# A change to a kernel

A Trainium2 kernel in raw Bass. Each change is traced through the code before it is run; then its result is given, and at the end why.

## The reference

~~~python
import numpy as np
import jax
import jax.numpy as jnp
def _softmax(x, axis=-1):
    return jax.nn.softmax(x, axis=axis)
def _gelu(x):
    return jax.nn.gelu(x, approximate=True)
def _silu(x):
    return jax.nn.silu(x)
def _sigmoid(x):
    return jax.nn.sigmoid(x)
def _layernorm(x, axis=-1, eps=1e-05):
    m = jnp.mean(x, axis=axis, keepdims=True)
    v = jnp.var(x, axis=axis, keepdims=True)
    return (x - m) / jnp.sqrt(v + eps)
def _scatter_add(tgt, idx, src, axis=0):
    return tgt.at[idx].add(src)
def _segment_sum(src, seg, n):
    return jax.ops.segment_sum(src, seg, n)
kernel_name = 'mk_prb_d1_jaxref_r8_9ae71d'
def setup_inputs(seed: int=0):
    np.random.seed(seed)
    _w = jnp.asarray
    def _L0_attn_setup():
        import jax, jax.numpy as jnp
        import numpy as np
        IN_DIM = 128
        OUT_DIM = 128
        key = jax.random.key(seed)
        ks = jax.random.split(key, 7)
        B, S = (4, 256)
        x = jax.random.normal(ks[0], (B, S, IN_DIM), dtype=jnp.float32)
        s = 1.0 / np.sqrt(IN_DIM)
        Wk = jax.random.uniform(ks[1], (OUT_DIM, IN_DIM), minval=-s, maxval=s, dtype=jnp.float32)
        Wq = jax.random.uniform(ks[2], (OUT_DIM, IN_DIM), minval=-s, maxval=s, dtype=jnp.float32)
        Wv = jax.random.uniform(ks[3], (OUT_DIM, IN_DIM), minval=-s, maxval=s, dtype=jnp.float32)
        bk = jax.random.uniform(ks[4], (OUT_DIM,), minval=-s, maxval=s, dtype=jnp.float32)
        bq = jax.random.uniform(ks[5], (OUT_DIM,), minval=-s, maxval=s, dtype=jnp.float32)
        bv = jax.random.uniform(ks[6], (OUT_DIM,), minval=-s, maxval=s, dtype=jnp.float32)
        return {'x': x, 'Wk': Wk, 'bk': bk, 'Wq': Wq, 'bq': bq, 'Wv': Wv, 'bv': bv}
    _L0_attn_in = _L0_attn_setup()
    def _L0_ffn_setup():
        import jax, jax.numpy as jnp
        import numpy as np
        D_MODEL = 128
        D_HIDDEN = 512
        NUM_BANKS = 16
        NUM_SELECTED = 2
        key = jax.random.key(seed)
        ks = jax.random.split(key, 7)
        s = 0.02
        return {'tensor': jax.random.normal(ks[0], (4, 128, D_MODEL), dtype=jnp.float32), 'Wr': jax.random.normal(ks[1], (D_MODEL, NUM_BANKS), dtype=jnp.float32) * s, 'br': jnp.zeros((NUM_BANKS,), dtype=jnp.float32), 'W1': jax.random.normal(ks[2], (NUM_BANKS, D_MODEL, D_HIDDEN), dtype=jnp.float32) * s, 'b1': jnp.zeros((NUM_BANKS, D_HIDDEN), dtype=jnp.float32), 'W2': jax.random.normal(ks[3], (NUM_BANKS, D_HIDDEN, D_MODEL), dtype=jnp.float32) * s, 'b2': jnp.zeros((NUM_BANKS, D_MODEL), dtype=jnp.float32)}
    _L0_ffn_in = _L0_ffn_setup()
    _d = {'L0_attn_x': _L0_attn_in['x'], 'L0_attn_Wk': _L0_attn_in['Wk'], 'L0_attn_bk': _L0_attn_in['bk'], 'L0_attn_Wq': _L0_attn_in['Wq'], 'L0_attn_bq': _L0_attn_in['bq'], 'L0_attn_Wv': _L0_attn_in['Wv'], 'L0_attn_bv': _L0_attn_in['bv'], 'L0_ffn_Wr': _L0_ffn_in['Wr'], 'L0_ffn_br': _L0_ffn_in['br'], 'L0_ffn_W1': _L0_ffn_in['W1'], 'L0_ffn_b1': _L0_ffn_in['b1'], 'L0_ffn_W2': _L0_ffn_in['W2'], 'L0_ffn_b2': _L0_ffn_in['b2']}
    _x0 = _d['L0_attn_x']
    _d['L0_attn_x'] = jax.random.normal(jax.random.fold_in(jax.random.key(seed), 1), (2, 1024, 128), dtype=_x0.dtype)
    del _x0
    return _d
def reference(L0_attn_x, L0_attn_Wk, L0_attn_bk, L0_attn_Wq, L0_attn_bq, L0_attn_Wv, L0_attn_bv, L0_ffn_Wr, L0_ffn_br, L0_ffn_W1, L0_ffn_b1, L0_ffn_W2, L0_ffn_b2):
    def _L0_attn_ref(x, Wk, bk, Wq, bq, Wv, bv):
        import jax, jax.numpy as jnp
        import numpy as np
        IN_DIM = 128
        OUT_DIM = 128
        k = jnp.einsum('bsi,oi->bso', x, Wk) + bk
        q = jnp.einsum('bsi,oi->bso', x, Wq) + bq
        v = jnp.einsum('bsi,oi->bso', x, Wv) + bv
        d = k.shape[-1]
        scores = jnp.einsum('bqd,bkd->bqk', q, k) * d ** (-0.5)
        S = x.shape[1]
        causal = jnp.tril(jnp.ones((S, S), dtype=bool))
        scores = jnp.where(causal, scores, -jnp.inf)
        attn = jax.nn.softmax(scores, axis=-1)
        return jnp.einsum('bqk,bkd->bqd', attn, v)
    def _L0_ffn_ref(tensor, Wr, br, W1, b1, W2, b2):
        import jax, jax.numpy as jnp
        import numpy as np
        D_MODEL = 128
        D_HIDDEN = 512
        NUM_BANKS = 16
        NUM_SELECTED = 2
        logits = jnp.einsum('bsd,de->bse', tensor, Wr) + br
        probs = jax.nn.softmax(logits, axis=-1)
        topv, topi = jax.lax.top_k(probs, NUM_SELECTED)
        gate = jnp.sum(jax.nn.one_hot(topi, NUM_BANKS, dtype=tensor.dtype) * topv[..., None], axis=-2)
        h = jax.nn.relu(jnp.einsum('bsd,edh->bseh', tensor, W1) + b1)
        y = jnp.einsum('bseh,ehm->bsem', h, W2) + b2
        out = jnp.einsum('bse,bsem->bsm', gate, y)
        return out
    x = L0_attn_x
    xn = _layernorm(x, axis=-1)
    x = x + _L0_attn_ref(xn, L0_attn_Wk, L0_attn_bk, L0_attn_Wq, L0_attn_bq, L0_attn_Wv, L0_attn_bv) + _L0_ffn_ref(xn, L0_ffn_Wr, L0_ffn_br, L0_ffn_W1, L0_ffn_b1, L0_ffn_W2, L0_ffn_b2)
    return x
_drawn_inputs = setup_inputs
def setup_inputs(seed=0):
    import zlib
    import numpy as np
    out = dict(_drawn_inputs(seed))
    spreads = {'L0_ffn_br': (0.0, 0.617), 'L0_ffn_b1': (0.0, 0.8), 'L0_ffn_b2': (0.0, 0.621)}
    factors = {'L0_attn_bk': 64.0,
     'L0_attn_bq': 30.672,
     'L0_ffn_Wr': 3.811,
     'L0_ffn_W1': 7.095,
     'L0_ffn_W2': 5.466,
     'L0_attn_Wq': 3.09}
    for name, (base, spread) in spreads.items():
        noise = np.random.default_rng([zlib.crc32(name.encode()), seed]).standard_normal(out[name].shape)
        drawn = base * np.exp(spread * noise) if base else spread * noise
        out[name] = jnp.asarray(drawn.astype(out[name].dtype))
    for name, factor in factors.items():
        out[name] = (out[name] * factor).astype(out[name].dtype)
    return out
~~~

## The kernel

This version passes the check below. Parts that the changes do not touch are left out, as marked.

~~~python
from contextlib import ExitStack
import concourse.bass as bass
from concourse import mybir
ALU = mybir.AluOpType
ACT = mybir.ActivationFunctionType
AX = mybir.AxisListType
F32 = mybir.dt.float32
F16 = mybir.dt.float16
I32 = mybir.dt.int32
P = 128
HUGE = 3.0e38
def attention_and_top2_experts(nc, x, Wk, bk, Wq, bq, Wv, bv, Wr, br, W1, b1, W2, b2, out):
    B, S, D = x.shape
    E = Wr.shape[1]
    HID = W1.shape[2]
    K = 2
    NT = B * S // P
    TB = S // P
    NCH = HID // P
    TILES = K * NT + E - 1
    EPS = 1e-5
    SCALE = float(D) ** -0.5
    G = 4
    NG = NT // G
    assert D == P and HID == NCH * P
    ROW = 2 * D + 4
# ... lines 27 to 31 left out
    RAW = 6
    WG = 2
    NST, NHB, NYB = 6, 3, 4
    XG = 12
# ... lines 36 to 41 stand in the diff
        def sb(name, shape, dt):
            return ctx.enter_context(nc.sbuf_tensor(name, shape, dt))
        def sem(name):
            return ctx.enter_context(nc.semaphore(name))
        xin = sb("xin", [P, NT, D], F32)
        xn = sb("xn", [P, NT, D], F32)
        xT = sb("xT", [P, NT * P], F32)
        qT = sb("qT", [P, NT * P], F32)
        kT = sb("kT", [P, NT * P], F32)
# ... lines 51 to 57 stand in the diff
        bvb = sb("bvb", [P, D], F32)
        b1rows = sb("b1rows", [P, HID], F32)
        b1parts = sb("b1parts", [P, HID], F16)
# ... lines 61 to 66 left out
        ident16 = sb("ident16", [P, P], F16)
        causal = sb("causal", [P, P], F32)
        before = sb("before", [P, P], F16)
        ones16 = sb("ones16", [P, P], F16)
        ones = sb("ones", [P, P], F32)
        tileno = sb("tileno", [P, TILES + 1], F32)
        scratch_i = sb("scratch_i", [P, TILES + 1], I32)
        blank = sb("blank", [P, ROW], F16)
        chosen = sb("chosen", [P, E, NT], F16)
        best = sb("best", [P, K, NT], F32)
# ... lines 77 to 83 stand in the diff
        slotrow = sb("slotrow", [P, K, NT], I32)
        cnt = sb("cnt", [P, E], I32)
        ntile = sb("ntile", [P, E], I32)
# ... lines 87 to 105 left out
        slot_space = sb("slot_space", [P, TILES * ROW], F16)
        slots = slot_space[:, :].rearrange("p (t c) -> p t c", t=TILES)
        rows = slot_space[:, 0:K * NT * ROW].rearrange("p (k t c) -> p k t c", k=K, t=NT)
# ... lines 109 to 111 left out
        ybuf = space[:, stage_w:stage_w + ybuf_w].bitcast(F32).rearrange("p (s d) -> p s d", s=NYB)
# ... lines 113 to 121 left out
        wqkvT = early(3 * D).rearrange("p (n d) -> p n d", n=3)
# ... lines 123 to 125 left out
        lg, lg2, hit, ex, incl, pos = (per_expert() for _ in range(6))
        oh = early(K * E * NT).rearrange("p (k e t) -> p k e t", k=K, e=E)
# ... lines 128 to 136 stand in the diff
            "p (k t c) -> p k t c", k=K, t=NT)
        wts_f = wts[:, :, :].rearrange("p e c -> p (e c)").bitcast(F32).rearrange("p (e c) -> p e c", e=E)
        stage_f = space[:, 0:stage_w].bitcast(F32).rearrange(
            "p (s c) -> p s c", s=NST)
        wts_i = wts[:, :, :].rearrange("p e c -> p (e c)").bitcast(I32).rearrange("p (e c) -> p e c", e=E)
        stage_i = space[:, 0:stage_w].bitcast(I32).rearrange("p (s c) -> p s c", s=NST)
        pS = [ctx.enter_context(nc.psum_tensor(f"pS{n}", [P, 1024], F32)) for n in range(2)]
        pT = [ctx.enter_context(nc.psum_tensor(f"pT{n}", [P, 512], F32)) for n in range(2)]
        pO = [ctx.enter_context(nc.psum_tensor(f"pO{n}", [P, 512], F32)) for n in range(2)]
# ... lines 146 to 154 left out
        blank_sent = sem("blank_sent")
        rows_sent = sem("rows_sent")
        slots_in = [sem(f"slots_in{n}") for n in range(NXG)]
        staged = [sem(f"staged{n}") for n in range(NST)]
        y_sent = [sem(f"y_sent{n}") for n in range(NYB)]
# ... lines 160 to 180 left out
        gap_done = sem("gap_done")
        ex_done = sem("ex_done")
# ... lines 183 to 199 left out
        pt_act = sem("pt_act")
        pt_dve = sem("pt_dve")
        o_done = sem("o_done")
        o_read = sem("o_read")
        xs_done = sem("xs_done")
        xs_copied = sem("xs_copied")
        l1_done = sem("l1_done")
        hi_done = sem("hi_done")
# ... lines 208 to 213 stand in the diff
        slots_v = slots_dram.rearrange("(p t) c -> p t c", p=P)
        pairs_v = pairs_dram.rearrange("(t p k) d -> p t k d", p=P, k=K)
# ... lines 216 to 219 left out
        def low_part(e):
            return wts[:, e, 0:4 * HID].rearrange("p (w a h) -> p w a h", w=2, a=2)[:, :, 1, :]
# ... lines 222 to 229 stand in the diff
        HIGH_LATE = {1: (14,), 3: (15,)}
        LOW_LATE = {1: (10,), 3: (11,), 5: (12,), 7: (13,), 9: (14,), 11: (15,)}
        def sums_bank(g):
            return pO[[t for t in SCALES if g in SCALES[t]][0] % 2]
        @block.sync
        def _(sp):
            def load_x(g):
                sp.dma_start(xin[:, G * g:G * g + G, :], x_v[:, G * g:G * g + G, :]).then_inc(x_in[g], 16)
            load_x(0)
            load_x(1)
            sp.dma_start(wr[:, :], Wr).then_inc(router_in, 16)
            load_x(2)
            sp.dma_start(brb[:, :], br.rearrange("(a e) -> a e", a=1).broadcast_to([P, E])).then_inc(router_in, 16)
            load_x(3)
            for n, w in enumerate((Wq, Wk, Wv)):
                sp.dma_start(wqkv[:, n, :], w).then_inc(proj_in, 16)
            sp.dma_start(bqk[:, 0:1], bq.rearrange("(p a) -> p a", a=1)).then_inc(proj_in, 16)
            sp.dma_start(bqk[:, 1:2], bk.rearrange("(p a) -> p a", a=1)).then_inc(proj_in, 16)
            def load_weights(n):
                if 2 * n >= RAW:
                    sp.wait_ge(wlo_done, 2 * n - RAW + 2)
                r = 2 * n % RAW
                sp.dma_start(raw[:, r:r + 2, 0, :], w1_v[:, 2 * n:2 * n + 2, :]).then_inc(w_in[n], 16)
                sp.dma_start(raw[:, r:r + 2, 1, :], w2_v[:, 2 * n:2 * n + 2, :]).then_inc(w_in[n], 16)
            load_weights(0)
            sp.dma_start(b1cols[:, :, :], b1.rearrange("e (p c) -> p e c", p=P)).then_inc(b1cols_in, 16)
            load_weights(1)
            load_weights(2)
            sp.dma_start(bvb[:, :], bv.rearrange("(a d) -> a d", a=1).broadcast_to([P, D])).then_inc(bias_in, 16)
            sp.wait_ge(blank_made, 1)
            for at in (0, 32):
                sp.dma_start(b1rows[at:at + E, :], b1).then_inc(bias_in, 16)
# ... lines 262 to 271 stand in the diff
            sp.wait_ge(b2_in, 16)
            for j in range(TILES):
                e = nc.s_assert_within(
                    sp.value_load(expert[0:1, j:j + 1]), 0, min(j, E - 1),
                    skip_runtime_bounds_check_because="every expert has a tile")
                if j < E:
                    sp.wait_ge(wlo_done, j + 1)
                if j >= NST:
                    sp.wait_ge(y_done, j - NST + 1)
                sp.dma_start(stage_i[:, j % NST, :],
                             wts_i[:, bass.ds(e, 1), KIT_AT // 2:EW // 2].rearrange("p a c -> p (a c)")).then_inc(staged[j % NST], 16)
            for n in range(NYB):
                sp.wait_ge(y_sent[n], 16 * len(range(n, TILES, NYB)))
            for n in range(NYL):
                sp.dma_start(pairs[:, TYL * n:TYL * n + TYL, :, :],
                             pairs_v[:, TYL * n:TYL * n + TYL, :, :]).then_inc(pairs_in[n], 16)
            for n in range(NYL):
                sp.wait_ge(res_done, n + 1)
                sp.dma_start(out_v[:, TYL * n:TYL * n + TYL, :], xin[:, TYL * n:TYL * n + TYL, :]).then_inc(out_sent, 16)
            sp.wait_ge(out_sent, 16 * NYL)
        @block.gpsimd
        def _(pool):
            made = [0]
            def step(ins):
                made[0] += 1
                ins.then_inc(pool_step, 1)
                pool.wait_ge(pool_step, made[0])
            pool.memset(epsc[:, :], EPS)
            step(pool.memset(ident[:, :], 0.0))
            pool.affine_select(out=ident[:, :], in_=ident[:, :], compare_op=ALU.not_equal, fill=1.0,
                               base=0, pattern=[[-1, P]], channel_multiplier=1).then_inc(ident_made, 1)
            pool.memset(b1rows[:, :], 0.0)
            step(pool.memset(blank[:, :], 0.0))
            pool.iota(blank[:, :].bitcast(I32)[:, D:D + 1], pattern=[[0, 1]], base=1 << 20,
                      channel_multiplier=0).then_inc(blank_made, 1)
            pool.memset(before[:, :], 1.0)
            for e in range(E):
                pool.memset(rev[:, e, :], float(E - e))
            pool.memset(keep[:, :, 1:NT], 1.0)
            pool.memset(keep[:, :, 0:1], 0.0)
            pool.memset(ones16[:, :], 1.0)
            step(pool.memset(ones[:, :], 1.0))
# ... lines 314 to 320 stand in the diff
            pool.affine_select(out=causal[:, :], in_=causal[:, :], compare_op=ALU.is_ge, fill=-HUGE,
                               base=0, pattern=[[-1, P]], channel_multiplier=1)
# ... lines 323 to 325 left out
            pool.tensor_tensor(diag[:, :], diag[:, :], ident[:, 32:32 + E], ALU.add).then_inc(consts, 1)
            sel = wts[:, :, KIT_AT + SEL:KIT_AT + SEL + P]
            step(pool.memset(sel, 0.0))
            for half in range(2):
                step(pool.affine_select(out=sel, in_=sel, compare_op=ALU.not_equal, fill=1.0,
                                        base=-32 * half, pattern=[[-1, E], [0, P]], channel_multiplier=1))
            def high(n):
                e = POOL_HIGH[n]
                pool.wait_ge(scale_done, e // WG + 1)
                pool.tensor_tensor(high_part(e), raw[:, e % RAW, :, :],
                                   wscale[:, e:e + 1, None].broadcast_to([P, 2, HID]), ALU.mult).then_inc(whi_pool, 1)
            pool.wait_ge(bias_in, 16 * 3)
            for g in range(NG):
                pool.wait_ge(xn_done, g + 1)
                here = slice(G * g, G * g + G)
                pool.tensor_tensor(xin[:, here, :], xin[:, here, :], bvb[:, None, :].broadcast_to([P, G, D]),
                                   ALU.add).then_inc(xbv_done, 1)
            for n in range(2):
                high(n)
            pool.wait_ge(blank_sent, 16)
            pool.wait_ge(rows_done, NG)
            pool.wait_ge(slotrow_done, 1)
            for t in range(NT):
                for k in range(K):
                    pool.indirect_dma_start(slots_dram, bass.IndirectOffsetOnAxis(ap=slotrow[:, k, t:t + 1], axis=0),
                                            rows[:, k, t, :], None).then_inc(rows_sent, 16)
            for n in range(2, len(POOL_HIGH)):
                high(n)
# ... lines 354 to 360 stand in the diff
        @block.scalar
        def _(act):
            act.wait_ge(ident_made, 1)
            def std_of(g):
                act.wait_ge(var_done, g + 1)
                nc.scalar.activation(std[:, G * g:G * g + G], mv[:, G * g:G * g + G, 1], ACT.Sqrt,
                                     bias=epsc[:, :]).then_inc(std_done, 1)
            def xT_copy(g):
                act.wait_ge(xT_done, g + 1)
                nc.scalar.copy(xT[:, G * P * g:G * P * (g + 1)], pT[g % 2][:, :]).then_inc(xT_copied, 1)
            def rows_hi(g):
                act.wait_ge(xn_done, g + 1)
                nc.scalar.copy(rows[:, 0, G * g:G * g + G, 0:D], xn[:, G * g:G * g + G, :]).then_inc(hi_rows, 1)
# ... lines 374 to 380 left out
            def squares(e):
                act.wait_ge(w_in[e // 2], 32)
                nc.scalar.activation(low_part(e), raw[:, e % RAW, :, :], ACT.Square, scale=16.0,
                                     accum_out=sumsq[:, e:e + 1]).then_inc(sq_done, 1)
# ... lines 385 to 387 left out
            nc.scalar.copy(wqkvT[:, :, :], pO[1][:, 0:3 * D].rearrange("p (n d) -> p n d", n=3)).then_inc(wT_copied, 1)
            act.wait_ge(proj_in, 16 * 5)
            for g in range(NG):
                for n, to in enumerate((qT, kT)):
                    act.wait_ge(proj_done, 3 * g + n + 1)
                    nc.scalar.activation(to[:, G * P * g:G * P * (g + 1)], pA(3 * g + n), ACT.Identity,
                                         bias=bqk[:, n:n + 1]).then_inc(proj_copied, 1)
                act.wait_ge(proj_done, 3 * g + 3)
                nc.scalar.copy(v[:, G * g:G * g + G, :],
                               pA(3 * g + 2).rearrange("p (t d) -> p t d", t=G)).then_inc(proj_copied, 1)
# ... lines 398 to 406 stand in the diff
                                     scale=wscale[:, e:e + 1]).then_inc(whi_act, 1)
            def softmax(t):
                n = (t % TB + 1) * P
                act.wait_ge(max_done, t + 1)
                if t >= 2:
                    act.wait_ge(pt_done, groups_until(t - 1))
                nc.scalar.activation(probs[:, t % 2, 0:n], pS[t % 2][:, 0:n], ACT.Exp, bias=negm[:, t:t + 1],
                                     scale=SCALE, accum_out=rsum[:, t:t + 1]).then_inc(exp_done, 1)
            def probsT_copy(t):
# ... lines 416 to 434 stand in the diff
            def xs_copy(j):
                act.wait_ge(xs_done, j + 1)
# ... lines 437 to 442 stand in the diff
                act.wait_ge(l1_done, j + 1)
                if j >= NHB:
                    act.wait_ge(l2_done, j - NHB + 1)
                nc.scalar.activation(hid[:, j % NHB, 0, :], pA(j), ACT.Relu).then_inc(hi_done, 1)
                for e in HIGH_LATE.get(j, ()):
# ... lines 448 to 453 stand in the diff
            def step(ins):
                made[0] += 1
                ins.then_inc(dve_step, 1)
                dve.wait_ge(dve_step, made[0])
            def moments(g):
                dve.wait_ge(x_in[g], 16)
                for t in range(G * g, G * g + G):
                    ins = dve.bn_stats(stats[:, t, :], xin[:, t, :])
                step(ins)
                for t in range(G * g, G * g + G):
                    ins = dve.bn_aggr(mv[:, t, :], stats[:, t, :])
                ins.then_inc(var_done, 1)
            def normalise(g):
                dve.wait_ge(std_done, g + 1)
                step(dve.reciprocal(rstd[:, G * g:G * g + G], std[:, G * g:G * g + G]))
                for t in range(G * g, G * g + G):
                    ins = dve.tensor_scalar(xn[:, t, :], xin[:, t, :], mv[:, t, 0:1], rstd[:, t:t + 1],
                                            ALU.subtract, ALU.mult)
                ins.then_inc(xn_done, 1)
            def rows_lo(g):
# ... lines 474 to 476 left out
                dve.tensor_copy(rows[:, 1, G * g:G * g + G, 0:2 * D],
                                rows[:, 0, G * g:G * g + G, 0:2 * D]).then_inc(rows_done, 1)
# ... lines 479 to 483 left out
            def scales(g):
                s = slice(WG * g, WG * g + WG)
                dve.wait_ge(sums_done, g + 1)
                step(dve.tensor_scalar(expo[:, s], sums_bank(g)[:, s].bitcast(I32), 1, None, ALU.logical_shift_right))
                step(dve.tensor_scalar(expo2[:, s], expo[:, s], float(127 << 22), None, ALU.add))
                step(dve.tensor_scalar(pw[:, s], expo2[:, s], 0xFF << 23, None, ALU.bitwise_and))
                dve.tensor_scalar(wscale[:, s].bitcast(I32), pw[:, s], -1.0, float((254 + 13) << 23), ALU.mult,
                                  ALU.add).then_inc(scale_done, 1)
                dve.scalar_tensor_tensor(out=wts_f[:, s, KIT_AT // 2 + CF], in0=pw[:, s].bitcast(F32),
                                         scalar=2.0 ** -26, in1=pw[:, s].bitcast(F32),
                                         op0=ALU.mult, op1=ALU.mult)
# ... lines 495 to 510 left out
            def by_token(a):
                return a.rearrange("p e t -> p t e")
# ... lines 513 to 515 left out
            for k, logits in enumerate((lg, lg2)):
# ... lines 517 to 520 left out
                if k == 0:
                    step(dve.scalar_tensor_tensor(out=lg2[:, :, :], in0=oh[:, 0, :, :], scalar=-HUGE,
                                                  in1=lg[:, :, :], op0=ALU.mult, op1=ALU.add))
                    step(dve.tensor_reduce(best[:, 1, :], by_token(lg2[:, :, :]), AX.X, ALU.max))
            dve.tensor_tensor(chosen[:, :, :], oh[:, 0, :, :], oh[:, 1, :, :], ALU.add).then_inc(chosen_done, 1)
# ... lines 526 to 531 stand in the diff
            def flat(a):
                return a.rearrange("p e t -> p (e t)")
            step(dve.tensor_tensor_scan(flat(incl[:, :, :]), flat(keep[:, :, :]), total, 0.0, ALU.mult, ALU.add))
            step(dve.tensor_tensor(flat(pos[:, :, :]), flat(incl[:, :, :]), total, ALU.subtract))
            step(dve.tensor_tensor(flat(pos[:, :, :]), flat(pos[:, :, :]), rank, ALU.add))
            step(dve.tensor_scalar(cnt[:, :], incl[:, :, NT - 1], 1.0, float(P - 1), ALU.max, ALU.add))
# ... lines 538 to 549 left out
            dve.scalar_tensor_tensor(out=slotrow[:, :, :], in0=posi[:, :, :], scalar=float(TILES),
                                     in1=posr[:, :, :], op0=ALU.mult, op1=ALU.add).then_inc(slotrow_done, 1)
            step(dve.tensor_tensor(past[:, :, :], cum[0:1, None, :].broadcast_to([1, TILES + 1, E]),
                                   tileno[0:1, :, None].broadcast_to([1, TILES + 1, E]), ALU.is_le))
            step(dve.tensor_reduce(expertf[:, :], past[:, :, :], AX.X, ALU.add))
# ... lines 555 to 564 stand in the diff
                else:
                    dve.wait_ge(whi_act, sum(a not in POOL_HIGH for a in range(e + 1)))
                dve.wait_ge(scale_done, e // WG + 1)
                dve.scalar_tensor_tensor(out=low_part(e), in0=raw[:, e % RAW, :, :], scalar=wscale[:, e:e + 1],
                                         in1=high_part(e), op0=ALU.mult, op1=ALU.subtract).then_inc(wlo_done, 1)
            def row_max(t):
                i = t % TB
                sc = pS[t % 2]
                dve.wait_ge(s_done, t + 1)
                if i:
                    step(dve.tensor_reduce(m0[:, t:t + 1], sc[:, 0:i * P], AX.X, ALU.max))
                step(dve.tensor_tensor_reduce(out=sc[:, i * P:(i + 1) * P], in0=sc[:, i * P:(i + 1) * P],
                                              in1=causal[:, :], scale=1.0, scalar=m0[:, t:t + 1] if i else -HUGE,
                                              op0=ALU.add, op1=ALU.max, accum_out=m1[:, t:t + 1]))
                dve.tensor_scalar(negm[:, t:t + 1], m1[:, t:t + 1], -SCALE, None, ALU.mult).then_inc(max_done, 1)
            def probsT_copy(t):
# ... lines 581 to 589 stand in the diff
                dve.wait_ge(o_done, t + 1)
                dve.wait_ge(xbv_done, t // G + 1)
                dve.scalar_tensor_tensor(out=xin[:, t, :], in0=pO[t % 2][:, 0:D], scalar=rinv[:, t:t + 1],
                                         in1=xin[:, t, :], op0=ALU.mult, op1=ALU.add).then_inc(o_read, 1)
            def b1_factors():
# ... lines 595 to 619 stand in the diff
                if j >= NYB:
                    dve.wait_ge(y_sent[j % NYB], 16 * (j // NYB))
                dve.scalar_tensor_tensor(out=ybuf[:, j % NYB, :], in0=pO[j % 2][:, 0:D],
                                         scalar=stage_f[:, j % NST, CF:CF + 1],
                                         in1=stage_f[:, j % NST, B2F:B2F + D],
                                         op0=ALU.mult, op1=ALU.add).then_inc(y_done, 1)
            for j in range(TILES):
# ... lines 627 to 631 left out
                    y_of(j - 2)
                for e in LOW_LATE.get(j, ()):
# ... lines 634 to 647 stand in the diff
        def _(pe):
            pe.wait_ge(ident_made, 1)
            def weight_sums(g, z):
                pe.wait_ge(sq_done, WG * z)
                if g:
                    pe.wait_ge(scale_done, g)
                s = slice(WG * g, WG * z)
                pe.matmul(sums_bank(g)[:, s], ones[:, :], sumsq[:, s], start=True, stop=False)
                pe.matmul(sums_bank(g)[:, s], ones[:, :], b1sum[:, s], start=False, stop=True).then_inc(sums_done, z - g)
            def x_transposes(g):
# ... lines 658 to 660 left out
                for i in range(G):
                    ins = pe.transpose(pT[g % 2][:, i * P:(i + 1) * P], xn[:, G * g + i, :], ident[:, :])
                ins.then_inc(xT_done, 1)
            def router(g):
                pe.wait_ge(xT_copied, g + 1)
                for t in range(G * g, G * g + G):
                    ins = pe.matmul(pO[0][:, t * E:(t + 1) * E], xT[:, t * P:(t + 1) * P], wr[:, :],
                                    start=True, stop=True)
                ins.then_inc(logits_done, 1)
# ... lines 670 to 676 left out
            for n in range(3):
                ins = pe.transpose(pO[1][:, n * D:(n + 1) * D], wqkv[:, n, :], ident[:, :])
            ins.then_inc(wT_done, 1)
# ... lines 680 to 684 left out
            for g in range(NG):
                cols = slice(G * P * g, G * P * (g + 1))
                for n in range(3):
                    if 3 * g + n >= 4:
                        pe.wait_ge(proj_copied, 3 * g + n - 3)
                    if n < 2:
                        ins = pe.matmul(pA(3 * g + n), wqkvT[:, n, :], xT[:, cols], start=True, stop=True)
                    else:
                        for i in range(G):
                            t = G * g + i
                            ins = pe.matmul(pA(3 * g + 2)[:, i * D:(i + 1) * D], xT[:, t * P:(t + 1) * P],
                                            wqkvT[:, 2, :], start=True, stop=True)
                    ins.then_inc(proj_done, 1)
# ... lines 698 to 704 left out
            def scores(t):
                n = (t % TB + 1) * P
                if t >= 2:
                    pe.wait_ge(exp_done, t - 1)
                if t == 0:
                    pe.wait_ge(proj_copied, 3 * NG)
                at = t // TB * S
                for a in range(0, n, 512):
                    z = min(a + 512, n)
                    ins = pe.matmul(pS[t % 2][:, a:z], qT[:, t * P:(t + 1) * P], kT[:, at + a:at + z],
                                    start=True, stop=True)
                ins.then_inc(s_done, 1)
            def probs_transposes(t):
                pe.wait_ge(exp_done, t + 1)
                if t >= 1:
                    pe.wait_ge(pt_act, t)
                    second = sum(u % TB + 1 > G for u in range(t))
                    if second:
                        pe.wait_ge(pt_dve, second)
                for a in range(0, t % TB + 1, G):
                    for j in range(a, min(a + G, t % TB + 1)):
                        ins = pe.transpose(pT[a // G][:, (j - a) * P:(j - a + 1) * P],
                                           probs[:, t % 2, j * P:(j + 1) * P], ident[:, :])
                    ins.then_inc(pt_done, 1)
            def attend(t):
                i = t % TB
                pe.wait_ge(pt_act, t + 1)
                if i + 1 > G:
# ... lines 733 to 764 stand in the diff
            def expert_of(j):
                return nc.s_assert_within(
# ... lines 767 to 776 left out
            def result_waits(r):
                pe.wait_ge(lo_done, r + 1)
                if r >= 2:
                    pe.wait_ge(y_done, r - 1)
            def hidden(j, e, r):
# ... lines 782 to 789 left out
                for c in range(NCH):
# ... lines 791 to 795 left out
                    ins = pe.matmul(to, w_lo, x_hi, start=False, stop=(c == NCH - 1), skip_group_check=True)
# ... lines 797 to 805 left out
                ins.then_inc(l1_done, 1)
                if r is not None:
                    last.then_inc(l2_done, 1)
                return after
            slot_transposes(0)
# ... lines 811 to 817 stand in the diff
                if j + 2 < TILES:
                    slot_transposes(j + 2)
            for r in (TILES - 2, TILES - 1):
                result_waits(r)
# ... lines 822 to 827 stand in the diff
    import numpy as np
    import concourse.bacc as bacc
# ... lines 830 to 841 left out
~~~

## The check

Each version is built for the chip and then run in the instruction-level simulator with its race detector on. The run must end, and the outputs must be finite and agree with the reference within bounds. A version can fail by a data race, a semaphore race, a deadlock, NaN or inf, wrong values, a read of memory that it has not written, or a refusal by the build. The simulator fills memory that was never written with NaN and refuses most reads of bytes that still belong to an earlier tile. The race detector takes semaphore waits and drains, with what follows from them, as order. Queue order serves between TensorE's matmuls and transposes, except in the row-tile case below; on another engine it does not order a compute instruction's write after an earlier compute instruction's read, whatever the distance. It also counts as data races, when nothing orders them, two engines on one PSUM bank and 32-partition quadrant, reads included; two matmuls from different row tiles of one tiling mode into one bank and quadrant; and two Pool instructions in which different Q7 cores both read or both write the same 16 partitions, the cores being counted from each operand's start partition. A wait on an engine's compute instruction covers its earlier compute instructions. Most reads of SBUF or PSUM bytes last written under another tensor's name are refused, padding included.

## Change 1, to the kernel above

~~~diff
--- before.py
+++ after.py
@@ -36,6 +36,7 @@
     NXG = -(-TILES // XG)
     NYL = 4
     TYL = NT // NYL
+    LATE = 2
     slots_dram = nc.dram_tensor("slots_dram", (P * TILES, ROW), F16).ap()
     pairs_dram = nc.dram_tensor("pairs_dram", (NT * P * K, D), F32).ap()
     with ExitStack() as ctx:
@@ -51,7 +52,7 @@
         v = sb("v", [P, NT, D], F32)
         wts = sb("wts", [P, E, EW], F16)
         raw = sb("raw", [P, RAW, 2, HID], F32)
-        probsT = sb("probsT", [P, 2, G * P], F32)
+        probsT0 = sb("probsT0", [P, 2, G * P], F32)
         wr = sb("wr", [P, E], F32)
         brb = sb("brb", [P, E], F32)
         bqk = sb("bqk", [P, 2], F32)
@@ -77,7 +78,6 @@
         pick = sb("pick", [P, NT], F32)
         exsum = sb("exsum", [P, NT], F32)
         gap = sb("gap", [P, NT], F32)
-        gate = sb("gate", [P, K, NT], F32)
         posk = sb("posk", [P, K, NT], F32)
         posi = sb("posi", [P, K, NT], I32)
         posr = sb("posr", [P, K, NT], I32)
@@ -128,9 +128,12 @@
         past = early((TILES + 1) * E, 1).rearrange("p (t e) -> p t e", e=E)
         hid = xT[:, 0:hid_w // 2].bitcast(F16).rearrange("p (s a h) -> p s a h", s=NHB, a=2)
         xslot = xT[:, hid_w // 2:(hid_w + xslot_w) // 2].bitcast(F16).rearrange("p (s c) -> p s c", s=3)
+        probsT = [probsT0, xT[:, 0:2 * G * P].rearrange("p (a n) -> p a n", a=2)]
         probs = xn[:, :, :].rearrange("p t d -> p (t d)").rearrange("p (a n) -> p a n", a=2)
         pairs = raw[:, 0:4, :, :].rearrange("p r w h -> p (r w h)").rearrange(
             "p (t k d) -> p t k d", k=K, d=D)
+        slots_f = slot_space[:, :].bitcast(F32).rearrange("p (t c) -> p t c", t=TILES)
+        rows_f = slot_space[:, 0:K * NT * ROW].bitcast(F32).rearrange("p (k t c) -> p k t c", k=K, t=NT)
         slots_i = slot_space[:, :].bitcast(I32).rearrange(
             "p (t c) -> p t c", t=TILES)
         rows_i = slot_space[:, 0:K * NT * ROW].bitcast(I32).rearrange(
@@ -208,6 +211,7 @@
         lo_done = sem("lo_done")
         l2_done = sem("l2_done")
         y_done = sem("y_done")
+        y_gated = sem("y_gated")
         res_done = sem("res_done")
         x_v = x.rearrange("b (t p) d -> p (b t) d", p=P)
         out_v = out.rearrange("b (t p) d -> p (b t) d", p=P)
@@ -222,8 +226,8 @@
         block = ctx.enter_context(nc.Block())
         def groups_until(t):
             return sum(-(-(u % TB + 1) // G) for u in range(t))
-        SQUARES = {3: (6,), 4: (7,), 5: (8,), 6: (9,), 8: (10,), 9: (11,), 10: (12,), 11: (13,), 12: (14,), 13: (15,)}
-        SCALES = {-1: (0, 1, 2), 6: (3,), 8: (4,), 11: (5,), 13: (6,), 15: (7,)}
+        SQUARES = {3: (6,), 4: (7,), 5: (8,), 6: (9,), 8: (10,), 9: (11,), 10: (12,), 11: (13,), 12: (14, 15)}
+        SCALES = {-1: (0, 1, 2), 5: (3,), 7: (4,), 10: (5,), 12: (6,), 13: (7,)}
         HIGH = {0: (2,), 1: (3,), 2: (4,), 3: (5,), 6: (6,), 7: (7,), 8: (8,), 9: (9,)}
         LOW = {0: (0, 1), 1: (2,), 2: (3,), 3: (4,), 4: (5,), 7: (6,), 8: (7,), 9: (8,), 10: (9,)}
         POOL_HIGH = (0, 1, 10, 11, 12, 13)
@@ -262,10 +266,12 @@
             sp.dma_start(slots_v, blank[:, None, :].broadcast_to([P, TILES, ROW])).then_inc(blank_sent, 16)
             sp.dma_start(wts_f[:, :, KIT_AT // 2 + B2F:KIT_AT // 2 + B2F + D],
                          b2.rearrange("(a e) d -> a e d", a=1).broadcast_to([P, E, D])).then_inc(b2_in, 16)
-            for n in range(RAW // 2, E // 2):
+            for n in range(RAW // 2, E // 2 - 1):
                 load_weights(n)
             sp.wait_ge(rows_sent, 16 * K * NT)
             for n in range(NXG):
+                if n == 1:
+                    load_weights(E // 2 - 1)
                 a, z = XG * n, min(XG * n + XG, TILES)
                 sp.dma_start(slots[:, a:z, :], slots_v[:, a:z, :]).then_inc(slots_in[n], 16)
             sp.wait_ge(expert_done, 1)
@@ -314,7 +320,7 @@
             pool.affine_select(out=before[:, :], in_=before[:, :], compare_op=ALU.is_gt, fill=0.0,
                                base=0, pattern=[[1, P]], channel_multiplier=-1)
             for k in range(K):
-                pool.iota(rows_i[:, k, :, D:D + 2], pattern=[[K * P, NT], [0, 2]], base=k, channel_multiplier=K)
+                pool.iota(rows_i[:, k, :, D:D + 1], pattern=[[K * P, NT], [0, 1]], base=k, channel_multiplier=K)
             pool.memset(causal[:, :], 0.0)
             step(pool.iota(scratch_i[:, :], pattern=[[1, TILES + 1]], base=0, channel_multiplier=0))
             pool.tensor_copy(tileno[:, :], scratch_i[:, :])
@@ -354,7 +360,7 @@
             for n in range(NXG):
                 pool.wait_ge(slots_in[n], 16)
             for j in range(TILES):
-                pool.wait_ge(y_done, j + 1)
+                pool.wait_ge(y_gated, j + 1)
                 pool.indirect_dma_start(pairs_dram, bass.IndirectOffsetOnAxis(ap=slots_i[:, j, D:D + 1], axis=0),
                                         ybuf[:, j % NYB, :], None, bounds_check=NT * P * K - 1,
                                         oob_is_err=False).then_inc(y_sent[j % NYB], 16)
@@ -398,9 +404,10 @@
                 if g < 2:
                     squares(2 * g + 2)
                     squares(2 * g + 3)
-            act.wait_ge(gap_done, 1)
-            nc.scalar.activation(ex[:, :, :], ex[:, :, :], ACT.Exp)
-            nc.scalar.activation(gap[:, :], gap[:, :], ACT.Exp).then_inc(ex_done, 1)
+                if g == 0:
+                    act.wait_ge(gap_done, 1)
+                    nc.scalar.activation(ex[:, :, :], ex[:, :, :], ACT.Exp)
+                    nc.scalar.activation(gap[:, :], gap[:, :], ACT.Exp).then_inc(ex_done, 1)
             def high(e):
                 act.wait_ge(scale_done, e // WG + 1)
                 nc.scalar.activation(high_part(e), raw[:, e % RAW, :, :], ACT.Copy,
@@ -416,19 +423,23 @@
                 u = groups_until(t)
                 n = min(t % TB + 1, G) * P
                 act.wait_ge(pt_done, u + 1)
-                if t >= 1:
-                    act.wait_ge(o_done, t)
-                nc.scalar.copy(probsT[:, 0, 0:n], pT[0][:, 0:n]).then_inc(pt_act, 1)
-            softmax(0)
-            softmax(1)
-            for t in range(NT):
-                probsT_copy(t)
-                for e in SQUARES.get(t, ()):
-                    squares(e)
-                if t + 2 < NT:
-                    softmax(t + 2)
-                for e in HIGH.get(t, ()):
-                    high(e)
+                if t >= 2:
+                    act.wait_ge(o_done, t - 1)
+                nc.scalar.copy(probsT[t % 2][:, 0, 0:n], pT[0][:, 0:n]).then_inc(pt_act, 1)
+            def attention(a, z):
+                softmax(a)
+                softmax(a + 1)
+                probsT_copy(a)
+                for t in range(a, z):
+                    if t + 1 < z:
+                        probsT_copy(t + 1)
+                    if t + 2 < z:
+                        softmax(t + 2)
+                    for e in SQUARES.get(t, ()):
+                        squares(e)
+                    for e in HIGH.get(t, ()):
+                        high(e)
+            attention(0, NT - LATE)
             act.wait_ge(b1s_done, 1)
             nc.scalar.activation(b1parts[0:32 + E, :], b1rows[0:32 + E, :], ACT.Copy,
                                  scale=b1s[0:32 + E, :]).then_inc(b1hi_done, 1)
@@ -437,6 +448,11 @@
                 if j >= 3:
                     act.wait_ge(l1_done, j - 2)
                 nc.scalar.copy(xslot[:, j % 3, :], pT[j % 2][:, :].bitcast(F16)[:, 0:2 * D]).then_inc(xs_copied, 1)
+            def gated(r):
+                act.wait_ge(y_done, r + 1)
+                act.wait_ge(slots_in[r // XG], 16)
+                nc.scalar.activation(ybuf[:, r % NYB, :], ybuf[:, r % NYB, :], ACT.Copy,
+                                     scale=slots_f[:, r, D + 1:D + 2]).then_inc(y_gated, 1)
             xs_copy(0)
             xs_copy(1)
             for j in range(TILES):
@@ -448,6 +464,11 @@
                     high(e)
                 if j + 2 < TILES:
                     xs_copy(j + 2)
+                if j >= 3:
+                    gated(j - 3)
+            for r in range(TILES - 3, TILES):
+                gated(r)
+            attention(NT - LATE, NT)
         @block.vector
         def _(dve):
             made = [0]
@@ -526,6 +547,10 @@
             dve.tensor_tensor(ex[:, :, :], lg[:, :, :], over_experts(best[:, 0, :]), ALU.subtract)
             dve.tensor_tensor(gap[:, :], best[:, 1, :], best[:, 0, :], ALU.subtract).then_inc(gap_done, 1)
             scales(0)
+            dve.wait_ge(ex_done, 1)
+            step(dve.tensor_reduce(exsum[:, :], by_token(ex[:, :, :]), AX.X, ALU.add))
+            step(dve.reciprocal(rows_f[:, 0, :, D + 1], exsum[:, :]))
+            dve.tensor_tensor(rows_f[:, 1, :, D + 1], rows_f[:, 0, :, D + 1], gap[:, :], ALU.mult)
             dve.wait_ge(ranks_done, 1)
             rank = pO[0][:, 0:E * NT]
             total = pO[0][:, E * NT:2 * E * NT]
@@ -555,10 +580,6 @@
             dve.tensor_scalar(expert[:, :], expertf[:, :], float(E - 1), None, ALU.min).then_inc(expert_done, 1)
             scales(1)
             scales(2)
-            dve.wait_ge(ex_done, 1)
-            step(dve.tensor_reduce(exsum[:, :], by_token(ex[:, :, :]), AX.X, ALU.add))
-            step(dve.reciprocal(gate[:, 0, :], exsum[:, :]))
-            dve.tensor_tensor(gate[:, 1, :], gate[:, 0, :], gap[:, :], ALU.mult)
             def low(e):
                 if e in POOL_HIGH:
                     dve.wait_ge(whi_pool, POOL_HIGH.index(e) + 1)
@@ -581,9 +602,9 @@
                 if t % TB + 1 > G:
                     n = (t % TB + 1 - G) * P
                     dve.wait_ge(pt_done, groups_until(t) + 2)
-                    if t >= 1:
-                        dve.wait_ge(o_done, t)
-                    dve.tensor_copy(probsT[:, 1, 0:n], pT[1][:, 0:n]).then_inc(pt_dve, 1)
+                    if t >= 2:
+                        dve.wait_ge(o_done, t - 1)
+                    dve.tensor_copy(probsT[t % 2][:, 1, 0:n], pT[1][:, 0:n]).then_inc(pt_dve, 1)
             def attended(t):
                 dve.wait_ge(exp_done, t + 1)
                 step(dve.reciprocal(rinv[:, t:t + 1], rsum[:, t:t + 1]))
@@ -595,25 +616,29 @@
                 dve.wait_ge(consts, 2)
                 step(dve.tensor_tensor(b1tmp[0:32 + E, :], wscale[0:32 + E, :], diag[0:32 + E, :], ALU.mult))
                 dve.tensor_reduce(b1s[0:32 + E, :], b1tmp[0:32 + E, :], AX.X, ALU.add).then_inc(b1s_done, 1)
-            row_max(0)
-            row_max(1)
-            for t in range(NT):
-                for g in SCALES.get(t, ()):
-                    scales(g)
-                probsT_copy(t)
-                if t + 2 < NT:
-                    row_max(t + 2)
-                if t:
-                    attended(t - 1)
-                for e in LOW.get(t, ()):
-                    low(e)
-                if t == max(SCALES):
-                    b1_factors()
+            def attention(a, z):
+                row_max(a)
+                row_max(a + 1)
+                probsT_copy(a)
+                for t in range(a, z):
+                    if t + 2 < z:
+                        row_max(t + 2)
+                    if t + 1 < z:
+                        probsT_copy(t + 1)
+                    for g in SCALES.get(t, ()):
+                        scales(g)
+                    if t > a:
+                        attended(t - 1)
+                    for e in LOW.get(t, ()):
+                        low(e)
+                    if t == max(SCALES):
+                        b1_factors()
+                attended(z - 1)
+            attention(0, NT - LATE)
             dve.wait_ge(b1hi_done, 1)
             dve.scalar_tensor_tensor(out=b1parts[32:32 + E, :], in0=b1rows[32:32 + E, :],
                                      scalar=b1s[32:32 + E, :], in1=b1parts[32:32 + E, :], op0=ALU.mult,
                                      op1=ALU.subtract).then_inc(b1_done, 1)
-            attended(NT - 1)
             def y_of(j):
                 dve.wait_ge(l2_done, j + 1)
                 dve.wait_ge(staged[j % NST], 16 * (j // NST + 1))
@@ -634,14 +659,13 @@
                     low(e)
             y_of(TILES - 2)
             y_of(TILES - 1)
+            attention(NT - LATE, NT)
             for n in range(NYL):
                 dve.wait_ge(pairs_in[n], 16)
+                here = slice(TYL * n, TYL * n + TYL)
                 for k in range(K):
-                    for t in range(TYL * n, TYL * n + TYL):
-                        ins = dve.scalar_tensor_tensor(out=xin[:, t, :], in0=pairs[:, t, k, :],
-                                                       scalar=gate[:, k, t:t + 1], in1=xin[:, t, :],
-                                                       op0=ALU.mult, op1=ALU.add)
-                    if k == 0:
+                    ins = dve.tensor_tensor(xin[:, here, :], xin[:, here, :], pairs[:, here, k, :], ALU.add)
+                    if k + 1 < K:
                         step(ins)
                 ins.then_inc(res_done, 1)
         @block.tensor
@@ -733,32 +757,37 @@
                     pe.wait_ge(pt_dve, sum(u % TB + 1 > G for u in range(t + 1)))
                 if t >= 2:
                     pe.wait_ge(o_read, t - 1)
+                if t >= NT - LATE:
+                    pe.wait_ge(y_done, TILES)
                 if t == 0:
                     pe.wait_ge(slotrow_done, 1)
                 for g in SCALES.get(t if t != 1 else -1, ()):
                     pe.wait_ge(scale_done, g + 1)
                 for j in range(i + 1):
-                    ins = pe.matmul(pO[t % 2][:, 0:D], probsT[:, j // G, j % G * P:(j % G + 1) * P],
+                    ins = pe.matmul(pO[t % 2][:, 0:D], probsT[t % 2][:, j // G, j % G * P:(j % G + 1) * P],
                                     v[:, t // TB * TB + j, :], start=(j == 0), stop=(j == i))
                 ins.then_inc(o_done, 1)
-            scores(0)
-            scores(1)
-            probs_transposes(0)
-            scores(2)
-            for t in range(NT):
-                if t + 1 < NT:
-                    probs_transposes(t + 1)
-                attend(t)
-                if t + 3 < NT:
-                    scores(t + 3)
-                for g in SCALES.get(t + 1, ()):
-                    pe.wait_ge(o_read, t)
-                    weight_sums(g, g + 1)
+            def attention(a, z):
+                scores(a)
+                scores(a + 1)
+                probs_transposes(a)
+                if a + 2 < z:
+                    scores(a + 2)
+                for t in range(a, z):
+                    if t + 1 < z:
+                        probs_transposes(t + 1)
+                    for g in SCALES.get(t, ()):
+                        pe.wait_ge(o_read, t - 1)
+                        weight_sums(g, g + 1)
+                    if t + 3 < z:
+                        scores(t + 3)
+                    attend(t)
+            attention(0, NT - LATE)
             def slot_transposes(j):
                 if j % XG == 0:
                     pe.wait_ge(slots_in[j // XG], 16)
                 if j < 2:
-                    pe.wait_ge(pt_act, NT)
+                    pe.wait_ge(pt_act, NT - LATE)
                 to = pT[j % 2][:, :].bitcast(F16)
                 pe.transpose(to[:, 0:D], slots[:, j, 0:D], ident16[:, :])
                 pe.transpose(to[:, D:2 * D], slots[:, j, D:2 * D], ident16[:, :]).then_inc(xs_done, 1)
@@ -811,7 +840,7 @@
             slot_transposes(1)
             pe.wait_ge(expert_done, 1)
             pe.wait_ge(b1_done, 1)
-            pe.wait_ge(o_read, NT)
+            pe.wait_ge(o_read, NT - LATE)
             e = expert_of(0)
             for j in range(TILES):
                 e = hidden(j, e, j - 2 if j >= 2 else None)
@@ -822,6 +851,7 @@
                 for c in range(NCH):
                     last = result(r, c)
                 last.then_inc(l2_done, 1)
+            attention(NT - LATE, NT)
 _INS = ["L0_attn_x", "L0_attn_Wk", "L0_attn_bk", "L0_attn_Wq", "L0_attn_bq", "L0_attn_Wv", "L0_attn_bv",
         "L0_ffn_Wr", "L0_ffn_br", "L0_ffn_W1", "L0_ffn_b1", "L0_ffn_W2", "L0_ffn_b2"]
 def kernel(**inputs):
~~~

### Trace

1. The hunks in order, with NT=16, TB=8, E=16, TILES=47, LATE=2:
 - LATE: query tiles 14 and 15 move behind the experts.
 - `probsT` becomes two buffers, `probsT0` and `xT[:, 0:1024]`. `gate` is removed.
 - `slots_f` and `rows_f` are fp32 views; semaphore `y_gated` is new.
 - SQUARES and SCALES are retimed, which changes the `sums_bank` parity.
 - SP: `load_weights(7)` moves between slot loads 0 and 1.
 - Pool: the iota fills column D only, and the scatter waits on `y_gated`.
 - ACT: the exps move to g==0, `attention(a, z)` is added, and `gated(r)` works in place on `ybuf`.
 - DVE: the gates go into `rows_f[..., D+1]`; `attention` is split; the final add becomes `tensor_tensor`.
 - PE: `attention` is split, `weight_sums` precedes `attend`, and the waits become 14 and `y_done` 47.

2. Row layout. ROW is 260 fp16, or 130 fp32 words: 128 words of data, word 128 the index, word 129 the gate. Does anything still need the index in word 129? The Pool scatter uses `slots_i[:, j, D:D+1]`, `blank` sets only word D, and `rows_lo` copies 0:2D. Word 129 of `blank` is 0 from the memset, so padded slots get scale 0 and keep an out-of-bounds index. Nothing is unwritten.

3. Who writes word 129 before the send? DVE writes `rows_f[:, 0, :, D + 1]` under `step`, then the product into k=1. Both precede `slotrow_done` on DVE, for which Pool waits, and that wait covers them. The slot load back over the same bytes follows `wait_ge(rows_sent, 16 * K * NT)`. `gated` waits `slots_in[r // XG]`. Closed.

4. Can the moved exp deadlock? ACT at g=0 waits `gap_done`. DVE reaches that from the logits, before `scales(0)`. `scales(0)` needs sums of squares, and ACT issues squares 4 and 5 at g=1, but DVE needs them only after `gap_done`. `ex_done` is awaited after `scales(0)`, and ACT at g=0 waits for nothing that DVE does after `gap_done`. The router's position in PE order is only partly printed; the printed `router` needs `xT_copied`, not projection copies. No printed edge closes a cycle.

5. Weight loads. Load 3 needs `wlo_done` 2 (t=0), load 4 needs 4 (t=2), load 5 needs 6 (t=4), load 6 needs 8 (t=8), load 7 needs 10 (low(9), t=10). Squares 6 run at t=3, 8 at t=5, 10 at t=8, 12 at t=10, and 14 and 15 at t=12. Each comes after the low that frees its slot. Load 7 also sits behind `rows_sent`, but Pool scatters before `high(2)`, so its later scale waits do not hold it. Slots 1 to 3 arrive after t=10 and no phase-one instruction needs them.

6. Retimed sums, t=5, g=3. PE has issued transposes(6), which need exp 7, `pt_act` 6 and `pt_dve` 2. It then waits `o_read` 4, which is attended(3) in DVE trip 4. `weight_sums` waits `sq_done` 8, and squares(7) is in ACT trip 4. That trip needs copy(5), with `o_done` 4, and softmax(6), with scores(6) from PE trip 3. The bank is pO[5%2]=pO[1], last read by attended(3). DVE trip 5 does row_max(7), copy(6), whose transposes are already issued, and then scales(3). attend(5) waits `scale_done` 4 before overwriting the bank. Acyclic.

7. Last sums, t=12 and 13. g=6 uses pO[0] after `o_read` 11; g=7 uses pO[1] after `o_read` 12. The latter needs `sq_done` 16 from ACT trip 12, reached after copy(13), whose `o_done` 12 is attend(11). attend(13) then waits `scale_done` 8. The key -1 gives pO[1], and attend(1) waits scales 0 to 2. `b1_factors` runs at t=13, in phase one. HIGH and LOW hold too: high(6) at t=6 after scales(3) at 5, high(8) at t=8 after scales(4) at 7.

8. probsT double buffer. Copy(t) waits `o_done` t-1, which is attend(t-2), the last reader of that buffer. Copy(1) writes `xT[:, 0:256]`: are projections still reading xT? The copy waits `pt_done`, and those transposes follow all projections in PE order. DVE's first write to the xT half is t=5, behind `pt_done` likewise.

9. hid against probsT[1]. hid slots take 512 fp32 words each, so slots 0 and 1 overlap and `xslot` starts at 1536, clear. relu(0) waits `l1_done` 1, issued after attend(13), which itself waited `pt_act` 14 and `pt_dve` 6. That orders both the DVE write and the PE read. On return, copy(15) waits `pt_done`, after `result_waits(46)` with `lo_done` 47 and the result matmuls. Same tensor name, so no foreign-name read.

10. PSUM on return. scores(14) waits only `exp_done` 13, already old. Are ACT or DVE still reading pA in pS? `result_waits` waits `lo_done` 47 on the same PE queue. The low-half operation must follow the hidden read and `hi_done`; its lines are left out, but the protocol needs the high part. attend(14) has `pe.wait_ge(y_done, TILES)` for pO. pT: the last slot copy is consumed by hidden(46), so its transposed data was already read. At entry, slot_transposes(0) waits `pt_act` 14, and pT[1] is covered by attend(13)'s `pt_dve` wait. No bank is shared by two engines unordered.

11. Survival of qT, kT, v through the experts. Stage writes to `space` already ran during attention in the earlier code (gate `wlo_done` 1), so `space` cannot hold kT or v. The definition is left out, but hid and xslot are in xT, pairs in raw, slots in slot_space, probs in xn. None of these is qT, kT or v.

12. `gated` loop. ACT trip j does relu(j), xs_copy(j+2), then gated(j-3), needing `y_done` j-2. That y comes from DVE trip j-1 and from the result issued in hidden(j-1). y_of(j-2) needs y_sent of tile j-6, gated in ACT trip j-3. No cycle. DVE rewrites a ybuf slot only after `y_sent`, which follows `y_gated`. The last three are gated before ACT's second attention; PE can finish the results meanwhile. The scale is a [P,1] fp32 pointer, legal for ACTIVATE.

13. Second attention. PE: scores 14 and 15, transposes 14. ACT: softmax 14 and 15, copy 14. DVE: row_max 14 and 15, copy 14. Transposes(15) need exp 16, `pt_act` 15, `pt_dve` 7, all available before attend(14). attend(15) needs `o_read` 14, from phase one. SCALES, SQUARES, HIGH and LOW have no keys 14 or 15.

14. Final add. Is attended(15)'s xin[:,15] ordered before the n=3 read on DVE? The Vector page of the Trainium skill says queue position alone does not make a read-after-write safe. The `step(ins)` at n=0, k=0 waits on a later DVE instruction, covering attended(15). Tiles 0 to 3 at n=0 were covered by earlier steps. The k=1 add follows the k=0 step. The value is the gated y for both k, matching the old formula.

15. No fault found. The riskiest new access is copy(15) into xT over hid, closed by `pe.wait_ge(lo_done, r + 1)` and the following `pt_done` wait. Residual doubt lies in the left-out lines around the router and hidden copies. The forecast is a pass.

Verdict before the run: it passes the check (chance of passing: 84 in 100).

### Result

The version produced NaN or inf.

~~~text
NonfiniteError: slot_space has 4 nan elements, 0.01201923076923077%
~~~

## Trying a fix

The message names slot_space: 4 NaN elements are 0.01201923%, hence 33280 elements = 128 * 260, the shape of one scatter source `rows[:, k, t, :]` read as fp16. Change 1 writes the fp32 gates to `rows_f[:, 0, :, D + 1]` and `rows_f[:, 1, :, D + 1]`, where the iota had put small indices. A gate's low half can have all five fp16 exponent bits set and a nonzero fraction: 2046 of 65536 patterns, about 4 in 128 gates. The bits are valid; their fp16 reading is not finite. A repair must move whole rows as 32-bit integers, as `stage_i` and `wts_i` do. The slot load would read the same halves from `slots_dram`, so that tensor becomes I32, and the scatter, load and blank fill follow, avoiding casts.

~~~diff
--- before.py
+++ after.py
@@ -38,5 +38,5 @@
     TYL = NT // NYL
     LATE = 2
-    slots_dram = nc.dram_tensor("slots_dram", (P * TILES, ROW), F16).ap()
+    slots_dram = nc.dram_tensor("slots_dram", (P * TILES, ROW // 2), I32).ap()
     pairs_dram = nc.dram_tensor("pairs_dram", (NT * P * K, D), F32).ap()
     with ExitStack() as ctx:
@@ -264,5 +264,6 @@
             for at in (0, 32):
                 sp.dma_start(b1rows[at:at + E, :], b1).then_inc(bias_in, 16)
-            sp.dma_start(slots_v, blank[:, None, :].broadcast_to([P, TILES, ROW])).then_inc(blank_sent, 16)
+            sp.dma_start(slots_v, blank[:, :].bitcast(I32).rearrange("p (a c) -> p a c", a=1).broadcast_to(
+                [P, TILES, ROW // 2])).then_inc(blank_sent, 16)
             sp.dma_start(wts_f[:, :, KIT_AT // 2 + B2F:KIT_AT // 2 + B2F + D],
                          b2.rearrange("(a e) d -> a e d", a=1).broadcast_to([P, E, D])).then_inc(b2_in, 16)
@@ -274,5 +275,5 @@
                     load_weights(E // 2 - 1)
                 a, z = XG * n, min(XG * n + XG, TILES)
-                sp.dma_start(slots[:, a:z, :], slots_v[:, a:z, :]).then_inc(slots_in[n], 16)
+                sp.dma_start(slots_i[:, a:z, :], slots_v[:, a:z, :]).then_inc(slots_in[n], 16)
             sp.wait_ge(expert_done, 1)
             sp.wait_ge(b2_in, 16)
@@ -355,5 +356,5 @@
                 for k in range(K):
                     pool.indirect_dma_start(slots_dram, bass.IndirectOffsetOnAxis(ap=slotrow[:, k, t:t + 1], axis=0),
-                                            rows[:, k, t, :], None).then_inc(rows_sent, 16)
+                                            rows_i[:, k, t, :], None).then_inc(rows_sent, 16)
             for n in range(2, len(POOL_HIGH)):
                 high(n)
~~~

Every transfer of a whole row then carries 130 int32 words on both sides, so no gate half is read as fp16. The transposes read only columns 0 to 2D as fp16, and `gated` reads word 129 as fp32. Row bytes, semaphores and the row index stay the same. The new risks are the broadcast of the bitcast `blank` view and a left-out use of `slots_dram` as fp16. The late attention has not yet been shown to run, and may hide a second fault. Chance of passing: 85 in 100.

The patched version passed the check.

The pass confirms that the gate halves caused the stop and that the late attention keeps its order in the simulator; the patched version was not run on a chip. The patch only quiets the check: the same bytes move by the same transfers under the same waits. It gives up nothing of the change. The try says that a repair must move the rows as 32-bit integers, which is too strict: rows read as fp32 on both sides would hold no NaN here either, since an fp32 NaN needs an upper half whose five fp16 exponent bits are all set, and no finite fp16 value, index or gate has one. That form was not run. The blank fill, slot load and scatter ran only together, so none of these hunks is proven alone.

## Why change 1 failed

The simulator checks a DMA operand for NaN in the dtype of the view through which it is read; that rule is inferred from the message and the pass with integer rows. Before the change, word D+1 held an index below 4096, or 0 in `blank`, harmless as fp16.

Only the checker objects. The Trainium skill's DMA page makes memcpy the default operation and a cast one where source and destination dtypes differ; here both were fp16.

The trace in hindsight. Step 3 is where the forecast failed. It closed the gate word with "Who writes word 129 before the send?", checking only writer and order. Step 2 treated the row as fp32 words, without asking in which dtype the DMAs read it. The declarations and the scatter's source operand were printed.

Step 11 argued from stage timing that `space` cannot hold kT or v. That was needless: `kT = sb("kT", ...)` and `v = sb("v", ...)` are separate tensors.

Step 15's "No fault found" was false for this check, and its residual doubt pointed at router and hidden copies, away from the fault. The failing run stopped on the NaN and did not test the later ordering claims; the patched version keeps that schedule and passed.

To carry over. When a change packs an fp32 value into a row that DMAs move under a 16-bit float dtype, check each half's bit pattern for the NaN exponent: small non-negative integers are harmless there, arbitrary fp32 mantissas are not, and this simulator rejects them although the copy keeps the bytes.
